# A change to a kernel

A Trainium2 kernel in raw Bass. Each change is traced through the code before it is run; then its result is given, and at the end why.

## The inputs

From the reference program:

~~~python
kernel_name = 'mk_xattn_seq_d2_seqx_r2_c85a3e'
~~~

The reference program's inputs, by name, type and shape:

~~~text
x: float32 [4, 2048, 512]
ctx_1024: float32 [4, 154, 512]
mask_BxS2_bf1: bool [4, 154]
L0_xattn_Wq: float32 [512, 512]
L0_xattn_Wk: float32 [512, 512]
L0_xattn_Wv: float32 [512, 512]
L0_xattn_Wo: float32 [512, 512]
L0_xattn_g_q: float32 [512]
L0_xattn_g_c: float32 [512]
L0_xattn_g_out: float32 [512]
L1_xattn_W_q: float32 [512, 128]
L1_xattn_W_k: float32 [512, 128]
L1_xattn_W_v: float32 [512, 128]
L1_xattn_W_o: float32 [128, 512]
L1_xattn_w1: float32 [512, 512]
L1_xattn_b1: float32 [512]
L1_xattn_w2: float32 [512, 512]
L1_xattn_b2: float32 [512]
~~~

## The kernel

This version passes the check below. Parts that the changes do not touch are left out, as marked.

~~~python
from contextlib import ExitStack
import concourse.bass as bass
from concourse import mybir
F32 = mybir.dt.float32
F16 = mybir.dt.float16
U8 = mybir.dt.uint8
ALU = mybir.AluOpType
ACT = mybir.ActivationFunctionType
AX = mybir.AxisListType
P = 128
D = 512
C = D // P
B, S, SK = 4, 2048, 154
# ... lines 14 to 17 left out
T = 512
SUB = T // P
NT = B * S // T
TPB = S // T
H0, D0 = 16, 32
H1, D1 = 8, 16
G0 = H0 // 4
G1 = H1 // 4
# ... lines 26 to 30 left out
K1_ST, K1_BLK, K1_V, K1_VR = H1 * SK, H1 * SK, 2 * H1 * 32, 2 * G1 * 32
IMG1 = K1_ST + K1_BLK + K1_V + K1_VR
VAL = K0_V // 2
class Steps:
    def __init__(self, names):
        self.names = names.split() if isinstance(names, str) else list(names)
# ... lines 37 to 61 left out
PRE_DVE = Steps(["inv", "cnt", "cntv", "cntm", "cntr", "mc", "mg"] + by_chunks("wk") + ["ms", "mr0", "mr", "pw", "sc", "scr", "rm", "small_k", "ct"]
                + key_steps(0) + ["kl0"] + key_steps(1) + ["wq0", "wq1", "kl1"] + key_steps(2) + ["wq2", "wq3", "kl2"] + key_steps(3)
# ... lines 64 to 66 left out
ACT_F = Steps(nums("sq{}", SUB) + nums("xh{}", C) + nums("qh{}", G0) + ["negm"])
# ... lines 68 to 70 left out
PE_A = Steps(order_scores() + nums("y{}", SUB))
ACT_A = Steps(nums("er{}", 4) + [n for g in range(G0) for n in nums(f"e{g}" + "{}", 4)]
              + nums("oh{}", G0) + nums("sqy{}", SUB))
DVE_A = Steps(nums("o{}", G0) + ["dt", "dg", "rc"] + "rb0 on0 rb1 on1 rb2 on2 rb3 on3".split()
              + nums("y{}", SUB))
POOL_A = Steps(nums("ol{}", G0))
PE_B = Steps(nums("x2t{}", SUB) + ["q"] + nums("m{}", 16) + ["mt"]
             + [n for g in range(G1) for n in [f"r{g}"] + nums(f"s{g}" + "{}", 4) + [f"v{g}"]]
             + nums("xo{}", C) + nums("h{}", C) + nums("f{}", C))
ACT_B = Steps([n for s in range(SUB) for n in (f"xf{s}", f"x2h{s}")] + ["qh", "negm"] + [n for g in range(G1) for n in [f"er{g}"] + nums(f"e{g}" + "{}", 4)]
              + ["oh"] + nums("xh{}", C) + nums("h{}", C))
DVE_B = Steps("ms0 ms1 x2_0 ms2 x2_1 x2l0 ms3 x2_2 x2l1 x2_3 x2l2 x2l3".split() + ["ql"] + nums("mx{}", 16) + ["od0", "rc0", "on0", "od1", "rc1", "on1", "ot", "ol"]
              + ["xo0", "xo1", "xl0", "xo2", "xl1", "xo3", "xl2", "xl3"]
              + [n for f in range(C) for n in (f"hh{f}", f"hl{f}")] + nums("f{}", C))
POOL_B = Steps(nums("ry{}", SUB) + nums("xb{}", C))
def in_turn(units, banks):
    return [(u, banks[i % len(banks)]) for i, u in enumerate(units)]
RING_F = in_turn(PE_F.names, (0, 1))
READER_F = {"xb": ("dve", f"xn{C - 1}"), **{f"q{m}": ("dve", f"ql{m}") for m in range(G0)},
            **{f"m{n}": ("dve", f"mx{n}") for n in range(32)}, "mt": ("act", "negm")}
RING_A = in_turn([n for n in PE_A.names if n[0] not in "wv"], (0, 1))
READER_A = {**{f"s{g}{j}": ("act", f"e{g}{j}") for g in range(G0) for j in range(4)},
            **{f"r{q}": ("act", f"er{q}") for q in range(4)}, **{f"y{s}": ("dve", f"y{s}") for s in range(SUB)}}
RING_B = in_turn(nums("x2t{}", SUB) + ["q"] + nums("m{}", 16) + ["mt"] + [n for g in range(G1) for n in [f"r{g}"] + nums(f"s{g}" + "{}", 4)] \
    + nums("xo{}", C) + nums("h{}", C) + nums("f{}", C), (0, 1))
READER_B = {**{f"x2t{s}": ("dve", f"x2l{s}") for s in range(SUB)}, "q": ("dve", "ql"), **{f"m{n}": ("dve", f"mx{n}") for n in range(16)}, "mt": ("act", "negm"),
            **{f"s{g}{j}": ("act", f"e{g}{j}") for g in range(G1) for j in range(4)},
            **{f"r{g}": ("act", f"er{g}") for g in range(G1)}, **{f"xo{m}": ("dve", f"xo{m}") for m in range(C)},
            **{f"h{f}": ("act", f"h{f}") for f in range(C)}, **{f"f{m}": ("dve", f"f{m}") for m in range(C)}}
QS0 = D0 ** -0.5 / WS
QS1 = D1 ** -0.5 / WS
def bank_before(ring, unit):
    same = [u for u, bank in ring if bank == dict(ring)[unit]]
    k = same.index(unit)
    return (same[k - 1], 0) if k else (same[-1], 1)
def bank_f(unit):
    return dict(RING_F)[unit]
def bank_a(unit):
    return dict(RING_A)[unit]
def bank_b(unit):
# ... lines 111 to 116 stand in the diff
    return isinstance(t, int) and t == NT - 1
def batch_of(t):
    return t // TPB
def build(nc, x, xt, ctx, ctx_t, mask, mask_t, wq, wk, wv, wo, gq, gc, gout, wq1, wk1, wv1, wo1, w1t, b1, w2t, b2, out):
    stack = ExitStack()
    with stack:
        def sb(name, shape, dt=F32):
            return stack.enter_context(nc.sbuf_tensor(name, shape, dt))
        def sem(name):
            return stack.enter_context(nc.semaphore(name))
        WQ, WO, W1, W2 = (sb(n, [P, 2, C, D], F16) for n in ("WQ", "WO", "W1", "W2"))
        WQ1 = sb("WQ1", [P, 2, C, P], F16)
        WO1 = sb("WO1", [P, 2, 1, D], F16)
        ident = sb("ident", [P, P])
        gout_b = sb("gout_b", [P, D])
        gq_c, gc_c, b1_c, b2_c = (sb(n, [P, C]) for n in ("gq_c", "gc_c", "b1_c", "b2_c"))
        one = sb("one", [P, 1])
        mhalf = sb("mhalf", [P, SUB])
        img0 = sb("img0", [P, IMG0], F16)
        img1 = sb("img1", [P, IMG1], F16)
        o = 0
        Kblk = img0[:, o:o + K0_BLK].rearrange("p (m k) -> p m k", m=G0); o += K0_BLK
        Kst = img0[:, o:o + K0_ST].rearrange("p (h k) -> p h k", h=H0); o += K0_ST
        VE0 = img0[:, o:o + K0_V].bitcast(F32); o += K0_V
        V0, E0, E0r = VE0[:, 0:D], VE0[:, D:D + P], VE0[:, D + P:]
        V0r = img0[:, o:o + K0_VR].bitcast(F32)
        o = 0
        K1st = img1[:, o:o + K1_ST].rearrange("p (h k) -> p h k", h=H1); o += K1_ST
        K1blk = img1[:, o:o + K1_BLK]; o += K1_BLK
        V1 = img1[:, o:o + K1_V].bitcast(F32).rearrange("p (h k) -> p h k", h=H1); o += K1_V
        V1r = img1[:, o:o + K1_VR].bitcast(F32).rearrange("p (g k) -> p g k", g=G1)
        xin = sb("xin", [P, SUB, D])
        xres = sb("xres", [P, SUB, D])
        xt_in = sb("xt_in", [P, C, T])
        ybuf = sb("ybuf", [P, SUB, D])
        AT = sb("AT", [P, 2, C, T], F16)
        Qs = sb("Qs", [P, 2, G0, T], F16)
        Qst = sb("Qst", [P, H0, T], F16)
        Pr = sb("Pr", [P, 12, T])
        Ou = ybuf
        AO = sb("AO", [P, 2, C, T], F16)
        DT = sb("DT", [P, 2, T])
        mx = sb("mx", [P, SUB, H0])
        negs = sb("negs", [64, T], F16)
        negm, negm1 = negs[0:H0, :], negs[32:32 + H1, :]
        dq = sb("dq", [P, G0, T // 32])
        rq = sb("rq", [P, G0, T // 32])
        junk = sb("junk", [P, D], F16)
        ss, r1, ssy, ry = (sb(n, [P, SUB]) for n in ("ss", "r1", "ssy", "ry"))
        ms, msy = sb("ms", [P, SUB]), sb("msy", [P, SUB])
        XT = sb("XT", [P, C, T])
        XH = sb("XH", [P, 2, 2, C, T], F16)
        XS, HS = XH[:, 0, :, :, :], XH[:, 1, :, :, :]
        Q1s = sb("Q1s", [P, 2, T], F16)
        Q1st = sb("Q1st", [P, 4, T], F16)
        OD = sb("OD", [P, G1, T])
        rq1 = sb("rq1", [P, G1, T // 32])
        O1s = sb("O1s", [P, 2, T], F16)
        mx1 = sb("mx1", [P, SUB, H1])
        Ht = sb("Ht", [P, 2, T])
        outb = sb("outb", [P, 2, D])
        mrow_u8 = sb("mrow_u8", [P, B * SK], U8)
        mcol_u8, mrem_u8 = (sb(n, [P, B], U8) for n in ("mcol_u8", "mrem_u8"))
        quad, par, sel = sb("quad", [P, 4]), sb("par", [P, 2]), sb("sel", [P, H1])
        inside = sb("inside", [P, 1])
        mcol, mrem, mquad = (sb(n, [P, B]) for n in ("mcol", "mrem", "mquad"))
        cnt, cntv, cntm, cntr = (sb(n, [P, B]) for n in ("cnt", "cntv", "cntm", "cntr"))
        ksum, kmean = sb("ksum", [P, 2, B]), sb("kmean", [P, 2, B])
        ssc, msc, rsc = (sb(n, [P, B + 1]) for n in ("ssc", "msc", "rsc"))
        scl, sclr = sb("scl", [P, B]), sb("sclr", [P, 2])
        junk2 = sb("junk2", [P, D], F16)
        def flat_f32(buf, pattern):
            return buf.bitcast(F32).rearrange(pattern)
        context = flat_f32(AO[:, :, :, :], "p a c t -> p (a c t)").rearrange("p (b d) -> p b d", b=B)
        context_rest = DT[:, 0, :]
        ctx32 = Pr[:, 5:10, :].rearrange("p s t -> p (s t)")[:, 0:C * B * SK].rearrange("p (c n) -> p c n", c=C)
        spare = XH[:, :, :, :, :].rearrange("p x a c t -> p (x a c t)")
        CT = spare[:, 0:2 * C * B * SK].rearrange("p (q c n) -> p q c n", q=2, c=C)
        K1s = spare[:, 2 * C * B * SK:2 * C * B * SK + 4 * B * SK].rearrange("p (b q a k) -> p b q a k", b=B, q=2, a=2)
        CTr = DT[:, 0, :].bitcast(F16).rearrange("p (q c n) -> p q c n", q=2, c=C)
        KT = Pr[:, 0:5, :].bitcast(F16).rearrange("p s t -> p (s t)")[:, 0:2 * G0 * B * SK].rearrange(
            "p (b q m k) -> p b q m k", b=B, q=2, m=G0)
        KF = flat_f32(Qs[:, :, :, :], "p q m t -> p (q m t)")[:, 0:2 * B * SK].rearrange("p (s b k) -> p s b k", s=2, b=B)
# ... lines 200 to 206 stand in the diff
        stage_small = {n: xres[:, i, :] for i, n in enumerate(SMALLS)}
        WKV = Qst[:, :, :].rearrange("p (w q c) n -> p w q c n", w=2, q=2)
        WKV1 = Q1st[:, :, :].rearrange("p (w q) (c n) -> p w q c n", w=2, c=C)
        pairs = [stack.enter_context(nc.psum_tensor(f"pair{i}", [P, 2, T], F32)) for i in range(4)]
        psum = [pair[:, i, :] for pair in pairs for i in range(2)]
        ring_f, ring_a, ring_b, bank_o, bank_d = psum[0:2], psum[2:4], psum[4:6], psum[6], psum[7]
        def dram(name, n, dt):
            return nc.dram_tensor(name, [B * P, n], dt, kind="Internal").ap()
        stacks_d = nc.dram_tensor("stacks_d", [32, B * 2 * H0 * SK], F16, kind="Internal").ap()
        keys_d, keys1_d = dram("keys_d", 2 * G0 * SK, F16), dram("keys1_d", 4 * SK, F16)
        values_d, rest_d = dram("values_d", VAL, F32), dram("rest_d", 4 * D0, F32)
        values1_d, rest1_d = dram("values1_d", H1 * 32, F32), dram("rest1_d", G1 * 32, F32)
        const_ready, weights_in, vec_in = sem("const_ready"), sem("weights_in"), sem("vec_in")
        small_in = {n: sem(f"{n}_in") for n in SMALLS}
        weight_in = {n: sem(f"{n}_in") for n in WEIGHTS}
        weight_g, pool_zero, dve_ones, ones_set = sem("weight_g"), sem("pool_zero"), sem("dve_ones"), sem("ones_set")
        pre_act, pre_pool, pre_pe, pre_dve = (sem(n) for n in ("pre_act", "pre_pool", "pre_pe", "pre_dve"))
        late_in, keys_rest_out = sem("late_in"), sem("keys_rest_out")
        ctx_t_in, ctx_in, mask_in = sem("ctx_t_in"), sem("ctx_in"), sem("mask_in")
        keys_out, stacks_out, keys1_out, values_out, values1_out = (sem(n) for n in ("keys_out", "stacks_out", "keys1_out", "values_out", "values1_out"))
        N_BLK0, N_KEYS0, N_VALUES0, N_IMAGE1 = 16 * 4, 16 * 3, 16 * 2, 16 * 9
        pe_f, act_f, dve_f, pool_f = (sem(n) for n in ("pe_f", "act_f", "dve_f", "pool_f"))
        pe_a, act_a, dve_a, pool_a = (sem(n) for n in ("pe_a", "act_a", "dve_a", "pool_a"))
        pe_b, act_b, dve_b, pool_b = (sem(n) for n in ("pe_b", "act_b", "dve_b", "pool_b"))
        xt_done = sem("xt_done")
        x_in, xres_in, blk0_in, keys0_in, values0_in, kv1_in = (sem(n) for n in ("x_in", "xres_in", "blk0_in", "keys0_in", "values0_in", "kv1_in"))
        stack0_in, stack1_in, max0_in, max1_in = (sem(n) for n in ("stack0_in", "stack1_in", "max0_in", "max1_in"))
        out_done = [sem("out_done0"), sem("out_done1")]
        N_STACK = 12 * 16
        block = stack.enter_context(nc.Block())
# ... lines 237 to 244 left out
        def _(sp):
            def value(v):
                return v if isinstance(v, int) else sp.to_reg(v)
# ... lines 248 to 252 left out
            def load_rows(t):
                sp.dma_start(xin[:, :, :], x[bass.ds(t * T, T), :].rearrange("(s p) d -> p s d", p=P)).then_inc(x_in, 16)
# ... lines 255 to 289 left out
            def load_image1(b_):
# ... lines 291 to 297 left out
                sp.dma_start(V1, values1_d[bass.ds(batch_of(b_) * P, P), :].rearrange("p (h k) -> p h k", h=H1)).then_inc(kv1_in, 16)
                sp.dma_start(V1r, rest1_d[bass.ds(batch_of(b_) * P, P), :].rearrange("p (g k) -> p g k", g=G1)).then_inc(kv1_in, 16)
            def store_keys():
                sp.wait_ge(pre_dve, PRE_DVE.upto(0, "kl3"))
                for b, signal in ((slice(0, 1), keys_out), (slice(1, B), keys_rest_out)):
# ... lines 303 to 354 left out
            def keep_x(f):
# ... lines 356 to 358 left out
                sp.dma_start(xres[:, :, :], x[bass.ds(f * T, T), :].rearrange("(s p) d -> p s d", p=P)).then_inc(xres_in, 16)
# ... lines 360 to 372 left out
            def step(f, a, b_):
                if b_ is not None:
                    for n in range(3):
                        stack1(b_, n)
                    stack_max1(b_)
                    next_image1(b_)
                if f is not None:
                    keep_x(f)
                    load_x(f)
                    load_xt(f)
                if a is not None:
                    next_keys0(a)
                    next_values0(a)
                if f is not None:
                    for n in range(3):
                        stack0(f, n)
                    next_blocks0(f)
                    stack_max0(f)
                if b_ is not None:
                    for n in range(4):
                        store(b_, n)
            load_x(0)
            sp.wait_ge(pre_act, PRE_ACT.upto(0, "wq3"))
            sp.wait_ge(pre_dve, PRE_DVE.upto(0, "wq3"))
            load_weight("w1")
            store_keys()
            sp.wait_ge(pool_zero, 4)
            sp.wait_ge(dve_ones, 2)
            sp.wait_ge(keys_out, 16)
            load_blocks0(0)
            store_stacks()
            load_xt(0)
            sp.wait_ge(pre_act, PRE_ACT.upto(0, "small_o"))
            sp.wait_ge(pre_dve, PRE_DVE.upto(0, "small_o"))
            keep_x(0)
            load_weight("w2")
            sp.wait_ge(stacks_out, 16 * 4)
            load_keys0(0)
            sp.wait_ge(pre_pe, PRE_PE.upto(0, "vvr"))
            for n in range(3):
                stack0(0, n)
# ... lines 414 to 424 stand in the diff
                    i = TPB * k + (n + 1)
                    last_of[:] = [s for s, ahead in (("f", 2), ("a", 1), ("b", 0)) if (n + 2 + ahead) % TPB == 0]
                    step(i + 2, i + 1, i)
            last_of.clear()
            step(NT - 1, NT - 2, NT - 3)
            step(None, NT - 1, NT - 2)
            step(None, None, NT - 1)
            for k in range(2):
                sp.wait_ge(out_done[k], 2 * 16 * NT)
        @block.gpsimd
        def _(pool):
            pool.memset(ident[:, :], 0.0).then_inc(const_ready, 1)
            pool.memset(quad[:, :], 0.0).then_inc(const_ready, 1)
            pool.memset(par[:, :], 0.0).then_inc(const_ready, 1)
            pool.memset(sel[:, :], 0.0).then_inc(const_ready, 1)
            pool.memset(mhalf[:, :], -0.5).then_inc(const_ready, 1)
            pool.memset(one[:, :], 1.0).then_inc(const_ready, 1)
            pool.memset(inside[:, :], 1.0).then_inc(const_ready, 1)
            pool.wait_ge(const_ready, 7)
            pool.affine_select(out=ident[:, :], in_=ident[:, :], compare_op=ALU.not_equal, fill=1.0, base=0,
                               pattern=[[-1, P]], channel_multiplier=1).then_inc(const_ready, 1)
            pool.affine_select(out=sel[:, :], in_=sel[:, :], compare_op=ALU.is_gt, fill=1.0, base=0,
                               pattern=[[D1, H1]], channel_multiplier=-1).then_inc(const_ready, 1)
            pool.affine_select(out=quad[:, :], in_=quad[:, :], compare_op=ALU.is_gt, fill=1.0, base=0,
                               pattern=[[32, 4]], channel_multiplier=-1).then_inc(const_ready, 1)
            pool.wait_ge(const_ready, 10)
            pool.affine_select(out=sel[:, :], in_=sel[:, :], compare_op=ALU.is_gt, fill=0.0, base=D1,
                               pattern=[[D1, H1]], channel_multiplier=-1).then_inc(const_ready, 1)
            pool.affine_select(out=quad[:, :], in_=quad[:, :], compare_op=ALU.is_gt, fill=0.0, base=32,
                               pattern=[[32, 4]], channel_multiplier=-1).then_inc(const_ready, 1)
# ... lines 455 to 474 left out
            def norm_x(f):
                pool.wait_ge(dve_f, DVE_F.upto(f, "ms"))
                pool.tensor_tensor(r1[:, :], ms[:, :], mhalf[:, :], ALU.pow).then_inc(pool_f, 1)
# ... lines 478 to 486 left out
            def add_b2(b_, m):
                pool.wait_ge(dve_b, DVE_B.upto(b_, f"xl{m}"))
                pool.tensor_tensor(XT[:, m, :], XT[:, m, :], b2_c[:, m:m + 1].to_broadcast([P, T]), ALU.add).then_inc(pool_b, 1)
            def step(f, a, b_):
                if b_ is not None:
                    for n in range(2):
                        norm_y(b_, n)
                if f is not None:
                    norm_x(f)
                if b_ is not None:
                    for n in range(2, 4):
                        norm_y(b_, n)
                if f is not None:
                    for n in range(4):
                        x_lo(f, n)
                if a is not None:
                    for n in range(4):
                        o_lo(a, n)
                if b_ is not None:
                    for n in range(4):
                        add_b2(b_, n)
            step(0, None, None)
            pool.wait_ge(late_in, 48)
            step(1, 0, None)
            step(2, 1, 0)
            with pool.Fori(1, NT - 2) as i:
                step(i + 2, i + 1, i)
            step(None, NT - 1, NT - 2)
            step(None, None, NT - 1)
        @block.scalar
        def _(act):
            def weight_hi(n):
                _, g, dst = BIG[n]
                act.wait_ge(weight_in[n], 16)
                for c in range(C):
                    act.activation(dst(0, c), stage[n][:, c, :], ACT.Copy,
                                   scale=WS if g is None else g[:, c:c + 1]).then_inc(pre_act, 1)
            def small_hi(n):
                act.wait_ge(small_in[n], 16)
                act.activation(SMALL[n][1](0), stage_small[n], ACT.Copy, scale=WS).then_inc(pre_act, 1)
            def key_hi(m):
                act.wait_ge(pre_dve, PRE_DVE.upto(0, f"kb{m}"))
                act.activation(KT[:, :, 0, m, :], KF[:, m % 2, :, :], ACT.Copy, scale=1.0 / WS).then_inc(pre_act, 1)
            def value_rows(b):
                act.wait_ge(pre_pe, PRE_PE.upto(0, f"v{b}"))
                act.activation(VE[:, b, 0:D], psum[(6, 7, 2, 3)[b]][:, :], ACT.Copy, scale=scl[:, b:b + 1]).then_inc(pre_act, 1)
            def store_keys1():
                act.wait_ge(pre_dve, PRE_DVE.upto(0, "k1l1"))
                act.dma_start(keys1_d.rearrange("(b p) n -> p b n", p=P),
                             K1s.rearrange("p b q a k -> p b (q a k)")).then_inc(keys1_out, 16)
            def store_values():
                act.wait_ge(pre_act, PRE_ACT.upto(0, f"ve{B - 1}"))
                act.wait_ge(pre_dve, PRE_DVE.upto(0, "er"))
                act.dma_start(values_d.rearrange("(b p) n -> p b n", p=P), VE).then_inc(values_out, 16)
                act.wait_ge(pre_dve, PRE_DVE.upto(0, "vr"))
                for b in range(B):
                    act.dma_start(rest_d[b * P:(b + 1) * P, :].rearrange("(g i) n -> i g n", g=G0),
                                 VRs[32 * b:32 * b + 32, :].rearrange("i (g n) -> i g n", g=G0)).then_inc(values_out, 16)
            def store_values1():
                act.wait_ge(pre_dve, PRE_DVE.upto(0, "v1r"))
                act.dma_start(values1_d.rearrange("(b p) n -> p b n", p=P),
                             V1s.rearrange("p b h k -> p b (h k)")).then_inc(values1_out, 16)
# ... lines 549 to 555 stand in the diff
                    act.wait_ge(act_f, ACT_F.upto(f, f"sq{s - 2}"))
                act.activation(junk[:, :] if s % 2 else junk2[:, :], xin[:, s, :], ACT.Square,
                               accum_out=ss[:, s:s + 1]).then_inc(act_f, 1)
            def x_hi(f, c):
                if c == 0 and not static_first(f):
                    act.wait_ge(pe_f, PE_F.upto(f - 1, "q3"))
                act.wait_ge(dve_f, DVE_F.upto(f, f"xn{c}"))
                act.activation(AT[:, 0, c, :], xt_in[:, c, :], ACT.Copy).then_inc(act_f, 1)
            def q_hi(f, m):
                act.wait_ge(pe_f, PE_F.upto(f, f"q{m}"))
                if m == 0 and not static_first(f):
                    act.wait_ge(stack0_in, N_STACK * f)
                act.activation(Qs[:, 0, m, :], ring_f[bank_f(f"q{m}")][:, :], ACT.Copy,
                               scale=QS0).then_inc(act_f, 1)
            def neg_max(f):
                act.wait_ge(pe_f, PE_F.upto(f, "mt"))
                if not static_first(f):
                    act.wait_ge(max0_in, 16 * f)
                act.activation(negm, ring_f[bank_f("mt")][0:H0, :], ACT.Copy, scale=-1.0).then_inc(act_f, 1)
            def exps(a, g, j):
                if g < 2 and j == 0 and not early(a):
                    act.wait_ge(pe_b, PE_B.upto(a - 2, f"v{g}"))
                act.wait_ge(pe_a, PE_A.upto(a, f"s{g}{j}"))
                act.activation(Pr[:, 4 * (g % 2) + j, :], ring_a[bank_a(f"s{g}{j}")][:, :], ACT.Exp).then_inc(act_a, 1)
            def exps_rest(a, q):
                if q < 2 and not early(a):
                    act.wait_ge(pe_b, PE_B.upto(a - 2, f"v{q}"))
                elif q >= 2 and not static_first(a):
                    act.wait_ge(pe_a, PE_A.upto(a - 1, "v3"))
                act.wait_ge(pe_a, PE_A.upto(a, f"r{q}"))
                act.activation(Pr[:, 8 + q, :], ring_a[bank_a(f"r{q}")][:, :], ACT.Exp).then_inc(act_a, 1)
# ... lines 587 to 607 left out
            def neg_max1(b_):
# ... lines 609 to 611 left out
                act.activation(negm1, ring_b[bank_b("mt")][0:H1, :], ACT.Copy, scale=-1.0).then_inc(act_b, 1)
# ... lines 613 to 627 left out
            def hidden(b_, f):
# ... lines 629 to 631 left out
                act.activation(Ht[:, f % 2, :], ring_b[bank_b(f"h{f}")][:, :], ACT.Relu, bias=b1_c[:, f:f + 1],
                               scale=1.0 / WS).then_inc(act_b, 1)
            def step(f, a, b_):
                if f is not None:
                    for n in range(4):
                        norm_x(f, n)
# ... lines 638 to 734 left out
            act.wait_ge(pre_act, PRE_ACT.upto(0, f"sq{B - 2}"))
            act.activation(junk2[:, :], context_rest, ACT.Square, accum_out=ssc[:, B:B + 1]).then_inc(pre_act, 1)
            act.wait_ge(pre_act, PRE_ACT.upto(0, f"sq{B}"))
            for s in range(SUB):
                norm_x(0, s)
            small_hi("small_k")
            weight_hi("wq")
            key_hi(0)
            for c in range(C):
                x_hi(0, c)
            key_hi(1)
            key_hi(2)
            small_hi("small_v")
            weight_hi("wv")
            key_hi(3)
            small_hi("small_q")
            small_hi("small_o")
            act.wait_ge(pre_pe, PRE_PE.upto(0, "kk"))
            act.wait_ge(pre_dve, PRE_DVE.upto(0, "sc"))
            for a in range(2):
                act.activation(K1s[:, :, 0, a, :].rearrange("p (h b) k -> p h b k", h=2),
                               pairs[2][:, :, 0:UNIT].rearrange("p h (b k) -> p h b k", b=2), ACT.Copy,
                               scale=par[:, a:a + 1]).then_inc(pre_act, 1)
            act.wait_ge(pre_dve, PRE_DVE.upto(0, "kl3"))
            q_hi(0, 0)
            q_hi(0, 1)
            weight_hi("wo")
            value_rows(0)
            value_rows(1)
            weight_hi("w1")
# ... lines 765 to 782 stand in the diff
                step(i + 2, i + 1, i)
            step(None, NT - 1, NT - 2)
            step(None, None, NT - 1)
        @block.vector
        def _(dve):
            def done(name):
                dve.wait_ge(pre_dve, PRE_DVE.upto(0, name))
            def act_done(name):
                dve.wait_ge(pre_act, PRE_ACT.upto(0, name))
            def pe_done(name):
                dve.wait_ge(pre_pe, PRE_PE.upto(0, name))
            def weight_lo(n, lo=0, hi=C):
                _, g, dst = BIG[n]
                for c in range(lo, hi):
                    act_done(f"{n}{c}")
                    dve.scalar_tensor_tensor(dst(1, c), stage[n][:, c, :], WS if g is None else g[:, c:c + 1],
                                             dst(0, c), ALU.mult, ALU.subtract).then_inc(pre_dve, 1)
            def small_lo(n):
                act_done(n)
                dve.scalar_tensor_tensor(SMALL[n][1](1), stage_small[n], WS, SMALL[n][1](0), ALU.mult,
                                         ALU.subtract).then_inc(pre_dve, 1)
            K_PAIR = (1, 2, 3, 1)
            def key_chain(m):
                src = pairs[K_PAIR[m]][:, :, 0:UNIT]
                kf = KF[:, m % 2, :, :]
                pe_done(f"k{m}")
                dve.tensor_tensor(kf.rearrange("p (h b) k -> p h b k", h=2), src.rearrange("p h (b k) -> p h b k", b=2),
                                  rmask.rearrange("p (h b) k -> p h b k", h=2), ALU.mult).then_inc(pre_dve, 1)
                done(f"kt{m}")
                dve.tensor_reduce(ksum[:, m % 2, :], kf, AX.X, ALU.add).then_inc(pre_dve, 1)
                done(f"ks{m}")
                dve.tensor_tensor(kmean[:, m % 2, :], ksum[:, m % 2, :], cntr[:, :], ALU.mult).then_inc(pre_dve, 1)
                done(f"km{m}")
                for b in range(B):
                    ins = dve.scalar_tensor_tensor(kf[:, b, :], inv[:, b, :], kmean[:, m % 2, b:b + 1], kf[:, b, :],
                                                   ALU.mult, ALU.add)
                ins.then_inc(pre_dve, 1)
            def key_lo(m):
                act_done(f"kh{m}")
                dve.scalar_tensor_tensor(KT[:, :, 1, m, :], KF[:, m % 2, :, :], 1.0 / WS, KT[:, :, 0, m, :],
                                         ALU.mult, ALU.subtract).then_inc(pre_dve, 1)
            def rest_rows():
                pe_done("vr")
                dve.tensor_scalar(VRs, psum[4][:, :], sclr[:, 0:1], None, ALU.mult).then_inc(pre_dve, 1)
            def value_rows1():
                pe_done("vv")
                dve.wait_ge(pool_zero, 5)
                dve.tensor_scalar(V1s[:, :, :, 0:D1], psum[5][:, :].rearrange("p (b h d) -> p b h d", b=B, h=H1), 1.0 / WS, None,
                                  ALU.mult).then_inc(pre_dve, 1)
                dve.tensor_copy(V1rs[:, :, D1:2 * D1], inside[:, :].unsqueeze(2).to_broadcast([P, H1, D1])).then_inc(pre_dve, 1)
# ... lines 833 to 839 stand in the diff
                if c == 0:
                    dve.wait_ge(xt_done, 16 * f + 16)
                    dve.wait_ge(pe_f, PE_F.upto(f, "xb"))
                dve.tensor_tensor(xt_in[:, c, :], ring_f[bank_f("xb")][:, :], xt_in[:, c, :], ALU.mult).then_inc(dve_f, 1)
            def q_lo(f, m):
                dve.wait_ge(act_f, ACT_F.upto(f, f"qh{m}"))
                if m == 0 and not static_first(f):
                    dve.wait_ge(stack0_in, N_STACK * f)
                dve.scalar_tensor_tensor(Qs[:, 1, m, :], ring_f[bank_f(f"q{m}")][:, :], QS0, Qs[:, 0, m, :],
                                         ALU.mult, ALU.subtract).then_inc(dve_f, 1)
            def maxima(f, n):
                m, s, half = n // 8, n % 8 // 2, n % 2
                dve.wait_ge(pe_f, PE_F.upto(f, f"m{n}"))
                dve.tensor_reduce(mx[:, s, 4 * m + 2 * half:4 * m + 2 * half + 2],
                                  ring_f[bank_f(f"m{n}")][:, 0:UNIT].rearrange("p (h k) -> p h k", h=2),
                                  AX.X, ALU.max).then_inc(dve_f, 1)
            def o_evac(a, m):
                if m == 0 and not static_first(a):
                    dve.wait_ge(pe_b, PE_B.upto(a - 1, "x2t3"))
                dve.wait_ge(pe_a, PE_A.upto(a, f"w{m}"))
                dve.tensor_copy(Ou[:, m, :], bank_o[:, :]).then_inc(dve_a, 1)
            def den(a):
                dve.wait_ge(pe_a, PE_A.upto(a, "v3"))
                dve.transpose(DT[:, 0, :], bank_d[:, :]).then_inc(dve_a, 1)
                dve.wait_ge(dve_a, DVE_A.upto(a, "dt"))
                dve.tensor_scalar(dq[:, :, :], DT[:, 0, :].rearrange("p (t r) -> p r t", r=32)[:, 0:G0, :], 1e-30, None,
                                  ALU.max).then_inc(dve_a, 1)
                dve.wait_ge(dve_a, DVE_A.upto(a, "dg"))
                dve.reciprocal(rq[:, :, :], dq[:, :, :]).then_inc(dve_a, 1)
            def spread(a, m):
                dve.wait_ge(dve_a, DVE_A.upto(a, f"on{m - 2}" if m >= 2 else "rc"))
                dve.transpose(DT[:, m % 2, :],
                              rq[:, m, :].unsqueeze(2).to_broadcast([P, T // 32, 32])).then_inc(dve_a, 1)
            def o_norm(a, m):
# ... lines 874 to 876 left out
                dve.tensor_tensor(Ou[:, m, :], DT[:, m % 2, :], Ou[:, m, :], ALU.mult).then_inc(dve_a, 1)
# ... lines 878 to 911 left out
            def o1_norm(b_, g):
# ... lines 913 to 917 left out
                dve.tensor_tensor(dst, src[:, :, 0:D1],
                                  rq1[:, g, :].unsqueeze(2).to_broadcast([P, T // 32, D1]), ALU.mult).then_inc(dve_b, 1)
# ... lines 920 to 934 left out
            def hidden(b_, f):
                dve.wait_ge(act_b, ACT_B.upto(b_, f"h{f}"))
                dve.tensor_copy(HS[:, 0, f, :], Ht[:, f % 2, :]).then_inc(dve_b, 1)
                dve.wait_ge(dve_b, DVE_B.upto(b_, f"hh{f}"))
                dve.tensor_tensor(HS[:, 1, f, :], Ht[:, f % 2, :], HS[:, 0, f, :], ALU.subtract).then_inc(dve_b, 1)
# ... lines 940 to 946 left out
            def step(f, a, b_):
# ... lines 948 to 950 left out
                if f is not None:
                    mean_x(f)
# ... lines 953 to 1120 left out
            mean_x(0)
# ... lines 1122 to 1156 left out
                                         pairs[2][:, :, 0:UNIT].rearrange("p h (b k) -> p h b k", b=2), par[:, a:a + 1],
                                         K1s[:, :, 0, a, :].rearrange("p (h b) k -> p h b k", h=2),
                                         ALU.mult, ALU.subtract).then_inc(pre_dve, 1)
            dve.wait_ge(pre_pool, PRE_POOL.upto(0, "ve"))
            dve.tensor_copy(VE[:, :, D:D + 3 * 33 + 1:33], mcol[:, :].unsqueeze(2).to_broadcast([P, B, 4])).then_inc(pre_dve, 1)
            dve.tensor_tensor(VE[:, :, D + P:D + P + 4], mrem[:, :].unsqueeze(2).to_broadcast([P, B, 4]),
                              quad[:, :].unsqueeze(1).to_broadcast([P, B, 4]), ALU.mult).then_inc(pre_dve, 1)
            weight_lo("wv")
            small_lo("small_q")
            small_lo("small_o")
            q_lo(0, 0)
            q_lo(0, 1)
            weight_lo("wo")
            maxima(0, 0)
            maxima(0, 1)
            maxima(0, 2)
            maxima(0, 3)
            maxima(0, 4)
            maxima(0, 5)
            maxima(0, 6)
            maxima(0, 7)
            weight_lo("w1")
            q_lo(0, 2)
            maxima(0, 8)
            maxima(0, 9)
            maxima(0, 10)
            maxima(0, 11)
            maxima(0, 12)
            maxima(0, 13)
            maxima(0, 14)
# ... lines 1187 to 1192 stand in the diff
            maxima(0, 18)
            maxima(0, 19)
            maxima(0, 20)
            maxima(0, 21)
            maxima(0, 22)
            maxima(0, 23)
            value_rows1()
            maxima(0, 24)
            maxima(0, 25)
            maxima(0, 26)
            maxima(0, 27)
            maxima(0, 28)
            maxima(0, 29)
# ... lines 1206 to 1213 stand in the diff
            step(None, NT - 1, NT - 2)
            step(None, None, NT - 1)
        @block.tensor
        def _(pe):
            PASSES = ((0, 0), (1, 0), (0, 1))
            def split_chunk(dst, lhs, rhs, c, chunks):
                for n, (p, q) in enumerate(PASSES):
                    ins = pe.matmul(dst, lhs(p, c), rhs(q, c), start=c == 0 and n == 0,
                                    stop=c == chunks - 1 and n == len(PASSES) - 1)
                return ins
            def split_matmul(dst, lhs, rhs, chunks):
                for c in range(chunks):
                    ins = split_chunk(dst, lhs, rhs, c, chunks)
                return ins
            def keep_busy(bank, n):
                for _ in range(n):
                    pe.matmul(bank[:, :], WQ[:, 0, 0, 0:P], WQ[:, 1, 0, :], start=True, stop=True)
            def act_done(name):
                pe.wait_ge(pre_act, PRE_ACT.upto(0, name))
            def dve_done(name):
                pe.wait_ge(pre_dve, PRE_DVE.upto(0, name))
            def keys_of(pair, weight):
                for half in range(2):
                    cols = slice(half * UNIT, (half + 1) * UNIT)
                    for c in range(C):
                        if weight == 0 and half == 0:
                            pe.wait_ge(pre_pool, PRE_POOL.upto(0, f"cl{c}"))
                            dve_done(f"wk{c}")
                        ins = split_chunk(pair[:, half, 0:UNIT], lambda p, c: WKV[:, 0, p, c, weight * P:(weight + 1) * P],
                                          lambda q, c: CT[:, q, c, cols], c, C)
                ins.then_inc(pre_pe, 1)
            def values_of(b):
                bank = psum[(6, 7, 2, 3)[b]]
                if b == 0:
                    dve_done("wv3")
                if b == 2:
                    dve_done("kt3")
                split_matmul(bank[:, :], lambda p, c: CT[:, p, c, b * SK:b * SK + KM], lambda q, c: WKV[:, 1, q, c, :],
                             C).then_inc(pre_pe, 1)
            def values_of_rest():
                dve_done("k1l1")
# ... lines 1255 to 1277 left out
            def x_spread(f):
                bank = free_f(f, "xb")
                pe.wait_ge(pool_f, POOL_F.upto(f, "r"))
                for s in range(SUB):
# ... lines 1282 to 1302 left out
            def max_transpose(f):
                bank = free_f(f, "mt")
                pe.wait_ge(dve_f, DVE_F.upto(f, "mx31"))
                for s in range(SUB):
# ... lines 1307 to 1387 left out
            def max_transpose1(b_):
                bank = free_b(b_, "mt")
                pe.wait_ge(dve_b, DVE_B.upto(b_, "mx15"))
                for s in range(SUB):
                    ins = pe.transpose(bank[0:H1, s * P:(s + 1) * P], mx1[:, s, :], ident[:, :])
# ... lines 1393 to 1447 left out
            def step(f, a, b_):
# ... lines 1449 to 1688 left out
                    for n in range(30, 32):
                        max_unit(f, n)
                if b_ is not None:
                    for n in range(2, 4):
                        ffn_out(b_, 1, n)
                if f is not None:
                    max_transpose(f)
                if b_ is not None:
                    for n in range(4):
                        ffn_out(b_, 2, n)
                    for n in range(4):
                        ffn_out(b_, 3, n)
            pe.wait_ge(const_ready, 8)
            act_done("wk0")
            for _ in range(8):
                pe.matmul(pairs[1][:, 0, 0:P], ident[:, :], ident[:, :], start=True, stop=True)
            keys_of(pairs[1], 0)
            pe.wait_ge(pre_pool, PRE_POOL.upto(0, "r"))
            for b in range(B):
                pe.transpose(psum[0][:, b * P:(b + 1) * P], rsc[:, b:b + 1].to_broadcast([P, P]), ident[:, :])
            pe.transpose(psum[1][:, 0:P], rsc[:, B:B + 1].to_broadcast([P, P]), ident[:, :]).then_inc(pre_pe, 1)
            keys_of(pairs[2], 1)
            keys_of(pairs[3], 2)
            dve_done("rm")
            x_spread(0)
            dve_done("kt0")
            keys_of(pairs[1], 3)
            dve_done("kt1")
            dve_done("small_k")
            for half in range(2):
# ... lines 1719 to 1727 stand in the diff
            query(0, 0, 3)
            query(0, 1, 0)
            query(0, 1, 1)
            query(0, 1, 2)
            query(0, 1, 3)
            values_of(0)
            values_of(1)
            max_unit(0, 0)
            max_unit(0, 1)
            max_unit(0, 2)
            max_unit(0, 3)
            max_unit(0, 4)
            max_unit(0, 5)
            max_unit(0, 6)
            max_unit(0, 7)
            query(0, 2, 0)
            query(0, 2, 1)
            query(0, 2, 2)
            query(0, 2, 3)
            values_of(2)
            max_unit(0, 8)
            max_unit(0, 9)
            max_unit(0, 10)
            max_unit(0, 11)
            max_unit(0, 12)
            max_unit(0, 13)
            max_unit(0, 14)
            max_unit(0, 15)
            query(0, 3, 0)
            query(0, 3, 1)
# ... lines 1758 to 1779 left out
            dve_done("v1r")
            act_done(f"ve{B - 1}")
            step(1, 0, None)
            step(2, 1, 0)
            with pe.Fori(1, NT - 2) as i:
                step(i + 2, i + 1, i)
            step(None, NT - 1, NT - 2)
            step(None, None, NT - 1)
def kernel(x, ctx_1024, mask_BxS2_bf1, L0_xattn_Wq, L0_xattn_Wk, L0_xattn_Wv, L0_xattn_Wo, L0_xattn_g_q,
# ... lines 1789 to 1793 left out
    def by_chunk(v):
        return np.asarray(v).reshape(C, P).T
    nc = bacc.Bacc("TRN2", target_bir_lowering=False, num_devices=1)
    arrays = {
        "x": np.asarray(x).reshape(B * S, D), "xt": np.asarray(x).reshape(NT, T, D).transpose(0, 2, 1).reshape(NT * D, T), "ctx": np.asarray(ctx_1024).reshape(B * SK, D), "ctx_t": np.asarray(ctx_1024).reshape(B * SK, D).T,
        "mask": np.asarray(mask_BxS2_bf1).view(np.uint8), "mask_t": np.asarray(mask_BxS2_bf1).view(np.uint8).T,
# ... lines 1800 to 1803 left out
        "w1t": np.asarray(L1_xattn_w1).T, "b1": by_chunk(L1_xattn_b1), "w2t": np.asarray(L1_xattn_w2).T, "b2": by_chunk(L1_xattn_b2),
# ... lines 1805 to 1808 left out
    out = nc.dram_tensor("out", (NT * D, T), F32, kind="ExternalOutput").ap()
    build(nc, *aps.values(), out)
    result = run_bass_kernel_spmd(nc, [arrays], core_ids=[0])
    return result.results[0]["out"].reshape(NT, D, T).transpose(0, 2, 1).reshape(B, S, D)
~~~

## The check

Each version is built for the chip and then run in the instruction-level simulator with its race detector on. The run must end, and the outputs must be finite and agree with the reference within bounds. A version can fail by a data race, a semaphore race, a deadlock, NaN or inf, wrong values, a read of memory that it has not written, or a refusal by the build. The simulator fills memory that was never written with NaN and refuses most reads of bytes that still belong to an earlier tile. The race detector takes semaphore waits and drains, with what follows from them, as order. Queue order serves between TensorE's matmuls and transposes, except in the row-tile case below; on another engine it does not order a compute instruction's write after an earlier compute instruction's read, whatever the distance. It also counts as data races, when nothing orders them, two engines on one PSUM bank and 32-partition quadrant, reads included; two matmuls from different row tiles of one tiling mode into one bank and quadrant; and two Pool instructions in which different Q7 cores both read or both write the same 16 partitions, the cores being counted from each operand's start partition. A wait on an engine's compute instruction covers its earlier compute instructions. Most reads of SBUF or PSUM bytes last written under another tensor's name are refused, padding included.

## Change 1, to the kernel above

~~~diff
--- before.py
+++ after.py
@@ -111,6 +111,8 @@
     return dict(RING_B)[unit]
 def static_first(t):
     return isinstance(t, int) and t == 0
+def second(t):
+    return isinstance(t, int) and t == 1
 def early(t):
     return isinstance(t, int) and t < 2
 def static_last(t):
@@ -200,7 +202,7 @@
         VE = Pr[:, 5:11, :].rearrange("p s t -> p (s t)")[:, 0:B * VAL].rearrange("p (b n) -> p b n", b=B)
         VRs = Pr[:, 11, :]
         V1s = OD[:, :, :].rearrange("p g (x h k) -> p (g x) h k", x=2, h=H1)
-        V1rs = DT[:, 1, 0:H1 * 32].rearrange("p (h k) -> p h k", h=H1)
+        V1rs = Ht[:, 1, T - H1 * 32:].rearrange("p (h k) -> p h k", h=H1)
         inv = Ht[:, :, :].rearrange("p a t -> p (a t)")[:, 0:B * SK].rearrange("p (b k) -> p b k", b=B)
         rmask = outb[:, :, :].rearrange("p a t -> p (a t)")[:, 0:B * SK].rearrange("p (b k) -> p b k", b=B)
         stage = {"wk": ybuf, "wv": ybuf, "wq": XT, "wo": context, "w1": XT, "w2": ybuf}
@@ -414,11 +416,11 @@
             stack_max0(0)
             sp.wait_ge(values_out, 16 * (B + 1))
             load_values0(0)
+            sp.wait_ge(keys_rest_out, 16)
+            step(1, 0, None)
             sp.wait_ge(values1_out, 16 * (B + 1))
             sp.wait_ge(keys1_out, 16)
             load_image1(0)
-            sp.wait_ge(keys_rest_out, 16)
-            step(1, 0, None)
             step(2, 1, 0)
             with sp.Fori(0, (NT - 4) // TPB) as k:
                 for n in range(TPB):
@@ -549,7 +551,9 @@
                 for b in range(B):
                     act.dma_start(rest1_d[b * P:(b + 1) * P, :].rearrange("(j i) (g k) -> i g j k", j=4, g=G1),
                                  V1rs[32 * b:32 * b + 32, :, :].rearrange("i (g j) k -> i g j k", g=G1)).then_inc(values1_out, 16)
-            def norm_x(f, s):
+            def norm_x(f, s, ahead=False):
+                if second(f) and not ahead:
+                    return
                 if s == 0:
                     act.wait_ge(x_in, 16 * f + 16)
                 if s >= 2:
@@ -765,18 +769,20 @@
             q_hi(0, 2)
             value_rows(2)
             weight_hi("w2")
+            for s in range(SUB):
+                norm_x(1, s, ahead=True)
             q_hi(0, 3)
             value_rows(3)
             store_values()
             neg_max(0)
-            store_values1()
-            store_keys1()
             act.wait_ge(late_in, 48)
             act.wait_ge(keys_out, 16)
             act.wait_ge(keys_rest_out, 16)
             act.wait_ge(stacks_out, 16 * 4)
             act.wait_ge(values_out, 16 * (B + 1))
             step(1, 0, None)
+            store_values1()
+            store_keys1()
             act.wait_ge(keys1_out, 16)
             step(2, 1, 0)
             with act.Fori(1, NT - 2) as i:
@@ -833,7 +839,9 @@
                 pe_done("vvr")
                 dve.tensor_scalar(V1rs[:, :, 0:D1], psum[6][:, 0:P].rearrange("p (h d) -> p h d", h=H1), inside[:, :], 1.0 / WS,
                                   ALU.mult, ALU.mult).then_inc(pre_dve, 1)
-            def mean_x(f):
+            def mean_x(f, ahead=False):
+                if second(f) and not ahead:
+                    return
                 dve.wait_ge(act_f, ACT_F.upto(f, "sq3"))
                 dve.tensor_scalar(ms[:, :], ss[:, :], 1.0 / D, EPS, ALU.mult, ALU.add).then_inc(dve_f, 1)
             def x_normed(f, c):
@@ -1187,6 +1195,7 @@
             maxima(0, 15)
             weight_lo("w2")
             q_lo(0, 3)
+            mean_x(1, ahead=True)
             maxima(0, 16)
             maxima(0, 17)
             rest_rows()
@@ -1206,8 +1215,8 @@
             maxima(0, 30)
             maxima(0, 31)
             dve.wait_ge(late_in, 48)
+            step(1, 0, None)
             dve.wait_ge(values1_out, 16 * (B + 1))
-            step(1, 0, None)
             step(2, 1, 0)
             with dve.Fori(1, NT - 2) as i:
                 step(i + 2, i + 1, i)
@@ -1719,9 +1728,9 @@
                 ins = split_matmul(pairs[2][:, half, 0:UNIT], lambda p, c: WKV1[:, 0, p, c, :],
                                    lambda q, c: CT[:, q, c, half * UNIT:(half + 1) * UNIT], C)
             ins.then_inc(pre_pe, 1)
-            dve_done("wq3")
             for _ in range(20):
                 pe.matmul(ring_f[bank_f("q0")][:, :], WKV[:, 0, 0, 0, 0:P], WKV[:, 0, 0, 1, :], start=True, stop=True)
+            dve_done("wq3")
             query(0, 0, 0)
             query(0, 0, 1)
             query(0, 0, 2)
~~~

### Trace

1. The hunks, in order.
 - `second(t)` is added: a host-side test for t == 1.
 - `V1rs` moves from `DT[:, 1, 0:256]` to `Ht[:, 1, 256:512]` (H1 * 32 = 256).
 - SP: `step(1, 0, None)` now precedes the waits on `values1_out` and `keys1_out` and `load_image1(0)`.
 - ACT: `norm_x` gets `ahead` and returns at once for tile 1 unless `ahead` is set. Four calls `norm_x(1, s, ahead=True)` go between `weight_hi("w2")` and `q_hi(0, 3)`. They touch xin, junk, junk2, ss, `x_in` and `act_f`.
 - ACT: `store_values1` and `store_keys1` move after `step(1, 0, None)`.
 - DVE: `mean_x` gets the same switch. `mean_x(1, ahead=True)` goes between `q_lo(0, 3)` and `maxima(0, 16)`. It touches ms, ss, `act_f` and `dve_f`.
 - DVE: the `values1_out` wait moves after `step(1, 0, None)`.
 - PE: the `dve_done("wq3")` wait moves after the 20 warm-up matmuls.

2. New place of `V1rs`. `inv` covers flat 0 to 615 of Ht, which is row 0 plus `Ht[:, 1, 0:104]`. `V1rs` starts at column 256 of row 1, so the two are disjoint. Its bytes are written by `value_rows1` on DVE: D1:2*D1 by `tensor_copy` and 0:D1 by `tensor_scalar`, which together fill all 32 columns per head. Both are ordinary SBUF writes under the name Ht.

3. Can something overwrite `V1rs`, `V1s` or `K1s` before the later stores have read them? `Ht[:, 1]` is next written by ACT `hidden(0, 1)`, `OD` by the B stage on DVE, and HS (which holds K1s, halves 4928 to 7391 of XH) by DVE `hidden`. All belong to b_ = 0, first reached in `step(2, 1, 0)`. DVE passes `dve.wait_ge(values1_out, 16 * (B + 1))` before that step, and ACT passes `act.wait_ge(keys1_out, 16)`. The count is one DMA plus B = 4, thus 80, which equals the wait. ACT's write to Ht comes behind B-stage results of DVE. In `step(1, 0, None)`, `spread` writes DT, which no longer holds `V1rs`. This suspicion closes on those two waits.

4. SP order. `load_image1(0)` still follows its two waits and still precedes `step(2, 1, 0)`. SP no longer needs `values1_out` before `step(1, 0, None)`, which matches ACT storing after its own step 1.

5. Is `ss` of tile 0 still in use when the ahead squares write it? ACT has run `x_hi(0, c)`, each behind `act.wait_ge(dve_f, DVE_F.upto(f, f"xn{c}"))`, and DVE issues `mean_x(0)` before the xn steps. A wait on an engine's compute instruction covers its earlier compute instructions, so the reads of ss are over. For ms, the Pool read that makes r1 precedes "xb" on PE (`pe.wait_ge(pool_f, POOL_F.upto(f, "r"))`), and DVE waited on "xb" in `x_normed`. Both close.

6. Is tile 1 in xin at that point? `norm_x(1, 0)` waits `x_in` >= 32. The body of `load_x` is left out. If the rows of tile 1 were issued only in SP's `step(1, 0, None)`, SP would stand before it on `values_out` >= 80, which ACT raises later in `store_values()`. That would be a cycle. If `load_x(0)` already fetches tile 1, the wait is met. The printed lines do not decide it.

7. Do the `act_f` counts still fit the new issue order? `ACT_F = Steps(nums("sq{}", SUB) + nums("xh{}", C) + nums("qh{}", G0) + ["negm"])` has 4 + 4 + 4 + 1 = 13 names per tile. With the numbering that the rest of the kernel uses, `upto(t, name)` is 13 t plus the name's place counted from 1. `Steps` is not in the diff, though its body is left out.
 In the prologue ACT raises `act_f` by one for each of: `norm_x(0, 0..3)` to 4; `x_hi(0, 0..3)` to 8; `q_hi(0, 0)`, `q_hi(0, 1)` to 10; `q_hi(0, 2)` to 11. `weight_hi` and `value_rows` raise `pre_act` instead.
 So at the inserted loop `act_f` is 11, with qh3 (12) and negm (13) of tile 0 still to come.

8. The loop by hand, assuming `x_in` has reached 32.
 - s = 0: no `act_f` wait; after it the count is 12.
 - s = 1: no `act_f` wait; after it the count is 13.
 - s = 2: `act.wait_ge(act_f, ACT_F.upto(f, f"sq{s - 2}"))` with f = 1 asks for 13 + 1 = 14.
 The count is 13. Only ACT's own instructions raise `act_f`, and the next raisers, sq2 itself, sq3, `q_hi(0, 3)` and `neg_max(0)`, all stand behind this wait on the same queue. Nothing can bring it to 14. Before the change, qh3 and negm had raised it to 13, so sq0 of tile 1 made 14 and the wait was met.

9. What follows elsewhere. DVE `q_lo(0, 3)` waits `act_f` >= 12, now met by the square s = 0 of tile 1 rather than by qh3. DVE can then read `Qs[:, 0, 3, :]` without ACT's write, and the PSUM bank of q3 while PE may still be writing it. DVE `mean_x(1, ahead=True)` waits 13 + 4 = 17, never reached. `dve_f` has the same displacement: "ms" of tile 1 is raised before mx16 to mx31 of tile 0, so the wait on "mx31" would be met one maximum early.

10. PE hunk. The 20 warm-up matmuls read WKV rows already needed by `keys_of`, and write the bank of q0, which `query(0, 0, 0)` opens afterwards on the same engine. The wait is kept before the query that reads the wq halves. That the bank's earlier reader has finished rests on the left-out ring lines; the moved wait does not change ACT's stall.

11. Weighing. The stall of ACT at s = 2 (13 against 14) is met on every schedule, and a missing second `x_in` load would only stall it one wait earlier. The early pass of `q_lo(0, 3)` is a possible data race around the same moment, but it depends on timing and on tile 1 having arrived. The forecast is a hang: ACT waits for ever on its own count, and SP, DVE and PE stop behind it.

Verdict before the run: it deadlocks (chance of passing: 4 in 100).

### Result

The version failed with a data race.

~~~text
PsumBankConflict: PSUM bank conflict (core 0): PE WRITE(pair0) and the earlier DVE READ(pair0) both use PSUM bank 0, partitions 0-31, and nothing orders them: the earlier instruction is DVE instruction #110 and engine PE is only synchronized with DVE instructions through #104.
Prior Instruction I-2284 : DVE TensorScalarPtr wait:S[act_f]>=12 out=[dt.float16@Qs_set+3584:[[4096, 128], [1, 512]]] in=[dt.float32@pair0_set:[[1024, 128], [1, 512]], 0.0027621358640099515, dt.float16@Qs_set+1536:[[4096, 128], [1, 512]]] op0=AluOpType.mult reverse0=False op1=AluOpType.subtract reverse1=False apply_transpose=False is_tensor_scalar_addr=False is_scalar_tensor_tensor=True is_tensor_tensor_scan=False negate_second_output=False  update:S[dve_f]++1
Current Instruction I-3836 :  PE Matmult wait:S[dve_f]>=23 out=[dt.float32@pair0_set:[[1024, 128], [1, 512]]] in=[dt.float16@AT_set:[[4096, 128], [1, 512]], dt.float16@WQ_set+384:[[4096, 128], [1, 128]]] start_tensor_calc=True stop_tensor_calc=False tile_size=(128, 128) tile_position=(0, 0) 
~~~

## Trying a fix

Step 9 found it. `act_f` >= 12 in the DVE line is `q_lo(0, 3)`: Qs offset 3584 is half 1, chunk 3. The PE line is `query(0, 3, 0)` opening bank 0, still to come. Both increments must follow `negm` and `mx31`.

~~~diff
--- before.py
+++ after.py
@@ -770,10 +770,10 @@
             value_rows(2)
             weight_hi("w2")
-            for s in range(SUB):
-                norm_x(1, s, ahead=True)
             q_hi(0, 3)
             value_rows(3)
             store_values()
             neg_max(0)
+            for s in range(SUB):
+                norm_x(1, s, ahead=True)
             act.wait_ge(late_in, 48)
             act.wait_ge(keys_out, 16)
@@ -1196,5 +1196,4 @@
             weight_lo("w2")
             q_lo(0, 3)
-            mean_x(1, ahead=True)
             maxima(0, 16)
             maxima(0, 17)
@@ -1215,4 +1214,5 @@
             maxima(0, 30)
             maxima(0, 31)
+            mean_x(1, ahead=True)
             dve.wait_ge(late_in, 48)
             step(1, 0, None)
~~~

`qh3` makes `act_f` 12 and `negm` 13 again, so sq0 gives the 14 that s = 2 asks for, and `mean_x` gets its 17. "ms" of tile 1 follows mx31. The squares still precede the late waits and the value stores. SP has its `values_out` and `negm` by then, so a cycle over `x_in` is unlikely. The remaining risk is a fault in the moved stores or SP order, resting on left-out lines. Chance of passing: 86 in 100.

The patched version passed the check.

The run confirms that the patched version passes in the simulator (it was not run on a chip), with qh3, `negm` and mx31 again counted before tile 1's steps. That cures the fault without added waits. It gives up the Squares' place before `q_hi(0, 3)`, `value_rows(3)`, `store_values()` and `neg_max(0)`, and the place of `mean_x(1, ahead=True)` before `maxima(0, 16)`. Of the value stores, the forecast's "still precede the late waits and the value stores" holds only for `store_values1()`. That the PE line is `query(0, 3, 0)` is likely, as `query` is left out.

## Why change 1 failed

The deciding rule, from the check and the message, is that nothing orders the two engines on one bank and quadrant. Before the change the twelfth `act_f` increment was qh3 itself, issued behind `act.wait_ge(pe_f, PE_F.upto(f, f"q{m}"))`, so `q_lo(0, 3)` was ordered after PE's q3 through ACT. A chip would be harmed: `q_lo` may read stale sums or a Qs half not yet written, and the Trainium skill's PSUM page says a TensorE write meeting a VectorE read in one bank and quadrant raises an error and can return wrong data.

The trace in hindsight. Step 9 had the failing access, but step 11 called it "a possible data race" that "depends on timing" and put the hang first. That ranking was not checked. In `q_lo` the only wait that stood for PE's q3 was the `act_f` count, and ACT reaches 12 without passing `q_hi(0, 3)`, so once tile 1 is loaded the pair is unordered on every schedule. It also arises at count 12, before ACT sticks at 13 against 14, and a stall shows only once the other engines stop.

Step 6 left open whether tile 1 was loaded. The message shows that the DVE line ran, so `act_f` had reached 12, and only tile 1's first Square could supply that without qh3; `x_in` had reached 32.

The arithmetic of steps 7 and 8 holds, so a hang would follow if the run went on (not run). The patched version has neither fault: qh3 and negm again bring the count to 13 before tile 1's Squares.

To carry over. When instructions that raise a counting semaphore are moved ahead of others on the same engine, recount every wait on it on all engines: a wait met early by the wrong increment leaves its accesses unordered unless something else orders them, and the race detector can report that before a hang further along is reached.
